# A change to a kernel

A Trainium2 kernel in raw Bass. Each change is traced through the code before it is run; then its result is given, and at the end why.

## The inputs

From the reference program:

~~~python
kernel_name = 'mk_xattn_ffn_d2_seqx_r4_e4c340'
~~~

The reference program's inputs, by name, type and shape:

~~~text
x: float32 [2, 512, 1024]
ctx_4096: float32 [2, 1024, 1024]
L0_xattn_x1_scale: float32 [1]
L0_xattn_x1_zp: float32 [1]
L0_xattn_x2_scale: float32 [1]
L0_xattn_x2_zp: float32 [1]
L0_ffn_gate_w: float32 [8, 1024]
L0_ffn_base_w: float32 [1024, 1024]
L0_ffn_base_b: float32 [1024]
L0_ffn_lora_A: float32 [8, 16, 1024]
L0_ffn_lora_B: float32 [8, 1024, 16]
L1_ffn_lora_A: float32 [8, 16, 1024]
L1_ffn_lora_B: float32 [8, 1024, 16]
L1_ffn_W: float32 [1024, 1024]
L1_ffn_bias: float32 [1024]
L1_ffn_lora_weights: float32 [8]
~~~

## The kernel

This version passes the check below. Parts that the changes do not touch are left out, as marked.

~~~python
from concourse import mybir
from contextlib import ExitStack
F32 = mybir.dt.float32
F32R = mybir.dt.float32r
BF16 = mybir.dt.bfloat16
U32 = mybir.dt.uint32
# ... lines 7 to 13 stand in the diff
    TILES = ROWS // P
    HALF = D // 2
# ... lines 16 to 21 stand in the diff
    QMAX = 255.0
    MID = 128.0
    MAGIC = 12582912.0
    QMM, FFN0, QK, PV, FFN1 = STAGES = range(5)
    JOBS = len(STAGES) * TILES
# ... lines 27 to 35 stand in the diff
    def rank(*stages):
        of = [n for n in range(N) if SEQ[n][1] in stages]
# ... lines 38 to 67 stand in the diff
                     ((b, FFN1, 1), lot("q2", b + 1, 6, 2) + lot("w0", b + 1, 0, 2)),
                     ((b, FFN1, 2), lot("w0", b + 1, 2, 3)), ((b, FFN1, 3), lot("w0", b + 1, 5, 3))]
        for j, lots in plan:
            window_units[POS[j]] += lots
    units = [u for n in range(N) for u in window_units[n]]
    unit_no = {u: i for i, u in enumerate(units)}
    es = ExitStack()
    with es:
        at = [(nc.sbuf_base + 31) // 32 * 32]
        size = {F32: 4, F32R: 4, BF16: 2, U32: 4}
        def place(name, shape, dt, over=None):
            if over is None:
                over = at[0]
                n = size[dt]
                for d in shape[1:]:
                    n *= d
                at[0] += (n + 31) // 32 * 32
            return nc.alloc_sbuf_tensor_at(name, shape, dt, offset=over), over
        x_sb, _ = place("x_sb", [P, TILES, D], F32)
        r0_hi, _ = place("r0_hi", [P, KT, D], F32R)
        r0_lo, _ = place("r0_lo", [P, KT, D], F32R)
        r1_hi, r1_hi_at = place("r1_hi", [P, KT, D], F32R)
        r1_lo, r1_lo_at = place("r1_lo", [P, KT, D], F32R)
        first_ctx, _ = place("first_ctx", [P, KT, D], F32, over=r1_hi_at)
        first_w0, _ = place("first_w0", [P, KT, D], F32, over=r1_lo_at)
        rt_hi, _ = place("rt_hi", [P, 2, KT, P], F32R)
        rt_lo, rt_lo_at = place("rt_lo", [P, 2, KT, P], F32R)
        q1_t = [place(f"q1_t{i}", [P, KT, P], BF16, over=rt_lo_at + i * KT * P * 4)[0] for i in range(2)]
        e_sb, e_at = place("e_sb", [P, TILES, D], F32)
        q2, _ = place("q2", [P, KT, D], BF16, over=e_at)
        rows, _ = place("rows", [P, D], F32)
        q1, _ = place("q1", [P, D], BF16)
        lowt_hi, _ = place("lowt_hi", [P, P], F32R)
# ... lines 101 to 108 stand in the diff
        bias, _ = place("bias", [P, D], F32)
        ident, _ = place("ident", [P, P], F32)
# ... lines 111 to 117 stand in the diff
        def cols(n=1):
            free[0] += n
            assert free[0] <= 112
# ... lines 121 to 124 left out
        row_f, col_f, col_add, d2 = cols(), cols(), cols(), cols()
        stats, mv = cols(12), cols(2 * TILES)
        var_eps, rstd = cols(TILES), cols(TILES)
        minus_half, coef, coef_raw = cols(), cols(), cols()
        q_scale, q_shift, q_mean, row_term = cols(), cols(), cols(), cols(TILES)
        neg_max, e_sum, e_inv = cols(2), cols(TILES), cols(TILES)
        top, gap, gap_exp, gap_den, top_w, idx_f = cols(8), cols(), cols(), cols(), cols(TOP), cols(TOP)
        expert_no, one_hot, expert_w = cols(EXPERTS), cols(TOP * EXPERTS), cols(EXPERTS)
        acc = es.enter_context(nc.psum_tensor("acc", [P, 2, D], F32))
        tp = es.enter_context(nc.psum_tensor("tp", [P, 2, HALF], F32))
        low_ps = es.enter_context(nc.psum_tensor("low_ps", [P, HALF], F32))
        lowt_ps = es.enter_context(nc.psum_tensor("lowt_ps", [P, HALF], F32))
        sem = lambda name: es.enter_context(nc.semaphore(name))
        scalars_in = sem("scalars_in")
        x_in = [sem(f"x_in{t}") for t in range(TILES)]
        first_ctx_in = [sem(f"first_ctx_in{k}") for k in range(KT)]
# ... lines 141 to 146 stand in the diff
        consts_ready = sem("consts_ready")
        pool_step = sem("pool_step")
        input_rstd_ready = sem("input_rstd_ready")
# ... lines 150 to 153 left out
        coef_ready = sem("coef_ready")
        input_var_ready = sem("input_var_ready")
        var_ready = sem("var_ready")
        rows_ready = sem("rows_ready")
        q1_ready = sem("q1_ready")
# ... lines 159 to 164 stand in the diff
        max_ready = sem("max_ready")
# ... lines 166 to 172 stand in the diff
        y1_ready = sem("y1_ready")
        row_term_ready = sem("row_term_ready")
        x_row_added = sem("x_row_added")
# ... lines 176 to 178 left out
        lowt_hi_done = sem("lowt_hi_done")
        tr_done = sem("tr_done")
        acc_done = sem("acc_done")
# ... lines 182 to 203 stand in the diff
                return POS[b - 1, FFN1, last] if b else None
            if m in ("v", "lora1a", "lora1b"):
                return POS[b, FFN0, last]
            if m == "w1":
                return POS[b, QK, last]
# ... lines 209 to 211 left out
        def _(sp):
            def load_x(t):
                sp.dma_start(x_sb[:, t, :], x[0, t * P:(t + 1) * P, :]).then_inc(x_in[t], 16)
            sp.dma_start(scalars, q_scalars.partition_broadcast(P)).then_inc(scalars_in, 16)
            load_x(0)
            for k in range(KT):
                sp.dma_start(first_ctx[:, k, :], ctx[0, k * P:(k + 1) * P, :]).then_inc(first_ctx_in[k], 16)
# ... lines 219 to 221 left out
            for k in range(KH):
                sp.dma_start(first_w0[:, k, :], w0_t[k * P:(k + 1) * P, :]).then_inc(first_w0_in[k], 16)
            sp.dma_start(coef_raw, lora_w).then_inc(coef_in, 16)
            sp.dma_start(gate_raw[:, :, :], gate_t).then_inc(gate_in, 16)
            for u in range(2):
                m, b, k = units[u]
                sp.dma_start(raw[:, u % RAW, :], unit_source(m, b, k)).then_inc(raw_in[u % RAW], 16)
            load_x(3)
            for k in range(KH, KT):
                sp.dma_start(first_w0[:, k, :], w0_t[k * P:(k + 1) * P, :]).then_inc(first_w0_in[k], 16)
# ... lines 232 to 237 stand in the diff
            steps = [0]
            def own(ins):
                steps[0] += 1
                ins.then_inc(pool_step, 1)
                pool.wait_ge(pool_step, steps[0])
# ... lines 243 to 248 left out
            for e in range(EXPERTS):
                last = nc.gpsimd.memset(expert_no[:, e:e + 1], float(e))
            own(last)
            nc.gpsimd.memset(top_w, 0.0).then_inc(consts_ready, 1)
            def inverse_deviation(n):
                _, s, t = SEQ[n]
                pool.wait_ge(input_var_ready if s == QMM else var_ready, norm_no(n) + 1)
                power = nc.gpsimd.tensor_tensor(out=rstd[:, t:t + 1], in0=var_eps[:, t:t + 1], in1=minus_half, op=ALU.pow)
                if s != QMM:
                    power.then_inc(rstd_ready, 1)
                    return
                own(power)
                if nth[QMM][n]:
                    pool.wait_ge(y1_ready, nth[QMM][n])
                own(nc.gpsimd.tensor_tensor(out=q_scale, in0=rstd[:, t:t + 1], in1=inv_s1, op=ALU.mult))
                own(nc.gpsimd.tensor_tensor(out=q_mean, in0=mv[:, 2 * t:2 * t + 1], in1=q_scale, op=ALU.mult))
                nc.gpsimd.tensor_tensor(out=q_shift, in0=z1, in1=q_mean, op=ALU.subtract).then_inc(input_rstd_ready, 1)
            def add_vector(n):
                _, s, t = SEQ[n]
                if s == QMM:
                    pool.wait_ge(x_row_added, nth[QMM][n] + 1)
                    pool.wait_ge(col_term_ready, SEQ[n][0] + 1)
                else:
                    pool.wait_ge(rows_ready, nth_float[n] + 1)
                    pool.wait_ge(bias_in, 16 * (2 * SEQ[n][0] + (1 if s == FFN0 else 2)))
                nc.gpsimd.tensor_tensor(out=x_sb[:, t, :], in0=x_sb[:, t, :], in1=(col_term if s == QMM else bias)[:, :],
                                        op=ALU.add).then_inc(x_added, 1)
# ... lines 276 to 281 stand in the diff
                    inverse_deviation(POS[b, NEXT_NORM[s], t])
                if n in nth_added:
                    add_vector(n)
                if n in NORM_X:
                    b, t = NORM_X[n]
                    inverse_deviation(POS[b, QMM, t])
        @block.vector
        def _(dve):
            steps = [0]
            def own(ins):
                steps[0] += 1
                ins.then_inc(dve_step, 1)
                dve.wait_ge(dve_step, steps[0])
            def norm_stats(n):
                _, s, t = SEQ[n]
                ready = input_var_ready if s == QMM else var_ready
                st = stats.rearrange("p (h c) -> p h c", h=2)
                nc.vector.bn_stats(out=st[:, 0, :], in_=x_sb[:, t, 0:HALF])
                own(nc.vector.bn_stats(out=st[:, 1, :], in_=x_sb[:, t, HALF:D]))
                own(nc.vector.bn_aggr(out=mv[:, 2 * t:2 * t + 2], in_=st))
                nc.vector.tensor_scalar(var_eps[:, t:t + 1], mv[:, 2 * t + 1:2 * t + 2], EPS, None,
                                        ALU.add).then_inc(ready, 1)
                dve.wait_ge(ready, norm_no(n) + 1)
            def round_q(dst, v):
                own(nc.vector.tensor_scalar(v, v, MAGIC, MAGIC, ALU.add, ALU.max))
                return nc.vector.tensor_scalar(dst, v, MAGIC + QMAX, MAGIC + MID, ALU.min, ALU.subtract)
            def make_rows(n):
                b, s, t = SEQ[n]
# ... lines 310 to 323 stand in the diff
                    nc.vector.tensor_scalar(rows[:, :], e_sb[:, t, :], e_inv[:, t:t + 1], None,
                                            ALU.mult).then_inc(rows_ready, 1)
                    return
                dve.wait_ge(rstd_ready, norm_no(n) + 1)
                nc.vector.tensor_scalar(rows[:, :], x_sb[:, t, :], mv[:, 2 * t:2 * t + 1], rstd[:, t:t + 1],
                                        ALU.subtract, ALU.mult).then_inc(rows_ready, 1)
            def split_low_half(n):
                for h in range(2):
                    ks = slice(h * KH, (h + 1) * KH)
                    dve.wait_ge(hi_done, 2 * n + h + 1)
                    nc.vector.tensor_tensor(out=rt_lo[:, n % 2, ks, :],
# ... lines 335 to 340 stand in the diff
                dve.wait_ge(unit_hi, u + 1)
                if m == "q2":
                    dve.wait_ge(rows_ready, nth_float[POS[b - 1, PV, k // 2]] + 1)
# ... lines 344 to 358 stand in the diff
                                        op=ALU.subtract).then_inc(first_lo, 1)
            def column_term(b):
                if b:
                    dve.wait_ge(x_added, nth_added[POS[b - 1, QMM, TILES - 1]] + 1)
                dve.wait_ge(colsum_done, b + 1)
                nc.vector.tensor_scalar(col_term[:, 0:HALF], low_ps[:, :], col_add, col_f, ALU.add, ALU.mult)
                nc.vector.tensor_scalar(col_term[:, HALF:D], lowt_ps[:, :], col_add, col_f, ALU.add,
                                        ALU.mult).then_inc(col_term_ready, 1)
            def take_sums(n):
# ... lines 368 to 370 left out
                if s == QK:
                    own(nc.vector.tensor_reduce(out=neg_max[:, 0:1], in_=a, axis=AX.X, op=ALU.max))
                    if nth[QK][n]:
                        dve.wait_ge(exp_done, nth[QK][n])
                    nc.vector.tensor_scalar(neg_max[:, 1:2], neg_max[:, 0:1], -1.0, None,
                                            ALU.mult).then_inc(max_ready, 1)
# ... lines 377 to 387 left out
            def invert_sum(n):
                t = SEQ[n][2]
                dve.wait_ge(exp_done, nth[QK][n] + 1)
                nc.vector.reciprocal(e_inv[:, t:t + 1], e_sum[:, t:t + 1]).then_inc(acc_free, 1)
# ... lines 392 to 404 stand in the diff
                nc.vector.tensor_tensor(out=gap, in0=top[:, 1:2], in1=top[:, 0:1], op=ALU.subtract).then_inc(gap_ready, 1)
                dve.wait_ge(gap_ready, nth[FFN0][n] + 1)
                own(nc.vector.tensor_copy(idx_f, idx[:, 0:TOP]))
                dve.wait_ge(gap_exp_ready, nth[FFN0][n] + 1)
# ... lines 409 to 415 left out
                own(nc.vector.tensor_tensor(out=expert_w, in0=one_hot[:, 0:EXPERTS], in1=one_hot[:, EXPERTS:], op=ALU.add))
                nc.vector.scalar_tensor_tensor(
                    out=low_s[:, :].rearrange("p (e r) -> p e r", e=EXPERTS),
                    in0=low[:, 0:ER].rearrange("p (e r) -> p e r", e=EXPERTS), scalar=SCALING,
# ... lines 420 to 426 stand in the diff
            nc.vector.reciprocal(inv_s1, s1)
            nc.vector.reciprocal(inv_s2, s2)
            nc.vector.tensor_scalar(d2, z2, -1.0, MID, ALU.mult, ALU.add)
            nc.vector.tensor_scalar(col_f, z1, -1.0, MID, ALU.mult, ALU.add)
# ... lines 431 to 433 left out
            nc.vector.tensor_scalar(col_add, d2, float(D), None, ALU.mult).then_inc(scalars_ready, 1)
            dve.wait_ge(scalars_ready, 1)
            dve.wait_ge(x_in[0], 16)
            norm_stats(POS[0, QMM, 0])
# ... lines 438 to 477 stand in the diff
                    norm_stats(POS[nb, QMM, nt])
            take_sums(N - 1)
        @block.scalar
        def _(act):
            def scale_rows(n):
                t = SEQ[n][2]
# ... lines 484 to 498 stand in the diff
                                     bias=row_term[:, t:t + 1]).then_inc(x_row_added, 1)
            def split_high_half(n):
                s = SEQ[n][1]
                for h in range(2):
                    ks = slice(h * KH, (h + 1) * KH)
                    act.wait_ge(tr_done, 2 * n + h + 1)
                    if s == QMM:
                        src = tp[:, h, 0:HALF // 2].bitcast(BF16).rearrange("p (k r) -> p k r", k=KH)
                        dst = q1_t[n % 2][:, ks, :]
                    else:
                        src = tp[:, h, :].rearrange("p (k r) -> p k r", k=KH)
                        dst = rt_hi[:, n % 2, ks, :]
                    nc.scalar.activation(dst, src, ACT.Copy).then_inc(hi_done, 1)
            def do_unit(u):
# ... lines 513 to 518 stand in the diff
                if m == "kt" and b == 0:
                    act.wait_ge(first_lo, 2 * KT)
                if m == "q2":
                    nc.scalar.activation(src, src, ACT.Identity, bias=z2, scale=inv_s2).then_inc(unit_hi, 1)
                    return
                hi, _ = unit_dest(m, k)
                if m == "lora1b":
                    act.wait_ge(coef_ready, 1)
                scale = coef if m == "lora1b" else 1.0
# ... lines 528 to 534 stand in the diff
            def exponentials(n):
                t = SEQ[n][2]
                act.wait_ge(max_ready, nth[QK][n] + 1)
                nc.scalar.activation(e_sb[:, t, :], acc[:, n % 2, :], ACT.Exp, bias=neg_max[:, 1:2],
                                     accum_out=e_sum[:, t:t + 1]).then_inc(exp_done, 1)
            def load_bias(b, s):
                if (b, s) != (0, FFN0):
                    last = (b - 1, FFN1, TILES - 1) if s == FFN0 else (b, FFN0, TILES - 1)
                    act.wait_ge(x_added, nth_added[POS[last]] + 1)
                act.dma_start(bias[:, :], (b0 if s == FFN0 else b1).partition_broadcast(P)).then_inc(bias_in, 16)
            def store(n):
# ... lines 546 to 565 stand in the diff
                        do, u = todo.pop(0)
# ... lines 567 to 595 stand in the diff
                act.wait_ge(out_done[t], 16 * BATCHES)
        @block.tensor
        def _(pe):
            def transposes(n):
                s = SEQ[n][1]
                if s == QMM:
                    pe.wait_ge(q1_ready, nth[QMM][n] + 1)
                else:
                    pe.wait_ge(rows_ready, nth_float[n] + 1)
                for h in range(2):
                    for i in range(KH):
                        k = h * KH + i
                        if s == QMM:
                            dst = tp[:, h, 0:HALF // 2].bitcast(BF16)[:, i * P:(i + 1) * P]
                            last = nc.tensor.transpose(dst, q1[:, k * P:(k + 1) * P], ident16[:, :])
                        else:
                            last = nc.tensor.transpose(tp[:, h, i * P:(i + 1) * P],
                                                       rows[:, k * P:(k + 1) * P], ident[:, :])
                    last.then_inc(tr_done, 1)
            def matrix_ready(s, b, k):
                if s == FFN0 and b == 0:
                    pe.wait_ge(first_lo, KT + k + 1)
                elif s == QMM and b == 0:
                    pe.wait_ge(first_lo, k + 1)
                else:
                    m = {QMM: "q2", FFN0: "w0", QK: "kt", PV: "v", FFN1: "w1"}[s]
                    pe.wait_ge(unit_lo, unit_no[m, b, k] + 1)
            def rows_split(n, h):
                if SEQ[n][1] == QMM:
# ... lines 625 to 695 stand in the diff
           L1_ffn_bias, L1_ffn_lora_weights):
    import numpy as np
    import concourse.bacc as bacc
    from concourse.bass_utils import run_bass_kernel_spmd
    P = 128
# ... lines 701 to 704 left out
    lora_a_t = lambda a: k_tiles(np.asarray(a).reshape(-1, a.shape[2]).T)
    lora_b_t = lambda a: c(np.asarray(a).transpose(0, 2, 1).reshape(-1, a.shape[1]))
    rank = L1_ffn_lora_A.shape[1]
    arrays = {
        "x": c(x), "ctx": c(ctx_4096), "ctx_t": c(np.asarray(ctx_4096).transpose(0, 2, 1)),
# ... lines 710 to 716 stand in the diff
    nc = bacc.Bacc("TRN2", target_bir_lowering=False, num_devices=1, dynamic_dma_scratch_size=1024)
    dram = {n: nc.dram_tensor(n, a.shape, mybir.dt.from_np(a.dtype), kind="ExternalInput").ap() for n, a in arrays.items()}
# ... lines 719 to 725 stand in the diff
~~~

## The check

Each version is built for the chip and then run in the instruction-level simulator with its race detector on. The run must end, and the outputs must be finite and agree with the reference within bounds. A version can fail by a data race, a semaphore race, a deadlock, NaN or inf, wrong values, a read of memory that it has not written, or a refusal by the build. The simulator fills memory that was never written with NaN and refuses most reads of bytes that still belong to an earlier tile. The race detector takes semaphore waits and drains, with what follows from them, as order. Queue order serves between TensorE's matmuls and transposes, except in the row-tile case below; on another engine it does not order a compute instruction's write after an earlier compute instruction's read, whatever the distance. It also counts as data races, when nothing orders them, two engines on one PSUM bank and 32-partition quadrant, reads included; two matmuls from different row tiles of one tiling mode into one bank and quadrant; and two Pool instructions in which different Q7 cores both read or both write the same 16 partitions, the cores being counted from each operand's start partition. A wait on an engine's compute instruction covers its earlier compute instructions. Most reads of SBUF or PSUM bytes last written under another tensor's name are refused, padding included.

## Change 1, to the kernel above

~~~diff
--- before.py
+++ after.py
@@ -7,7 +7,7 @@
 ALU = mybir.AluOpType
 ACT = mybir.ActivationFunctionType
 AX = mybir.AxisListType
-def two_layer_kernel(nc, x, ctx, ctx_t, q_scalars, gate_t, w0_t, b0, a0_t, bb0_t, a1_t, bb1_t, w1_t, b1, lora_w, out):
+def two_layer_kernel(nc, x, ctx, ctx_t, q_scalars, gate_t, w0_t, b0, a0_t, bb0_t, a1, bb1_t, w1_t, b1, lora_w, out):
     P = nc.NUM_PARTITIONS
     BATCHES, ROWS, D = x.shape
     KT = D // P
@@ -16,6 +16,7 @@
     KH = KT // 2
     EXPERTS, RANK = 8, 16
     ER = EXPERTS * RANK
+    LOW = ER + EXPERTS
     TOP = 2
     SCALING = 2.0
     EPS = 1e-5
@@ -27,9 +28,10 @@
     RAW = 3
     SEQ = []
     for b in range(BATCHES):
-        first = [(b, QMM, 0), (b, QMM, 1), (b, QMM, 2), (b, FFN0, 0), (b, FFN0, 1), (b, QMM, 3), (b, FFN0, 2), (b, FFN0, 3)]
+        first = [(b, QMM, 0), (b, QMM, 1), (b, QMM, 2), (b, FFN0, 0), (b, QMM, 3), (b, FFN0, 1), (b, FFN0, 2), (b, FFN0, 3)]
         if b:
-            first.insert(1, SEQ.pop())
+            first = [(b, QMM, 0), SEQ.pop(), (b, QMM, 1), (b, FFN0, 0), (b, QMM, 2), (b, FFN0, 1), (b, QMM, 3),
+                     (b, FFN0, 2), (b, FFN0, 3)]
         SEQ += first + [(b, s, t) for s in (QK, PV, FFN1) for t in range(TILES)]
     N = len(SEQ)
     POS = {j: n for n, j in enumerate(SEQ)}
@@ -38,30 +40,32 @@
         return {n: i for i, n in enumerate(of)}
     nth = {s: rank(s) for s in STAGES}
     nth_float = rank(FFN0, QK, PV, FFN1)
-    nth_lora = rank(FFN0, FFN1)
     nth_added = rank(QMM, FFN0, FFN1)
     nth_normed = rank(QMM, FFN0, PV)
-    has_lora = lambda s: s in (FFN0, FFN1)
     NEXT_NORM = {QMM: FFN0, FFN0: QK, PV: FFN1}
     PREV_SUM = {v: k for k, v in NEXT_NORM.items()}
     def norm_no(n):
         b, s, t = SEQ[n]
         return nth[QMM][n] if s == QMM else nth_normed[POS[b, PREV_SUM[s], t]]
     LOAD_X = {POS[j]: (b, t) for b in range(1, BATCHES) for t, j in enumerate(
-        [(b - 1, FFN1, 1), (b - 1, FFN1, 2), (b - 1, FFN1, 3), (b, QMM, 2)])}
+        [(b - 1, FFN1, 1), (b - 1, FFN1, 2), (b - 1, FFN1, 3), (b, FFN0, 0)])}
     NORM_X = {POS[j]: (b, t) for b in range(1, BATCHES) for t, j in enumerate(
-        [(b - 1, FFN1, 1), (b, QMM, 0), (b - 1, FFN1, 3), (b, FFN0, 0)])}
-    NORM_X |= {POS[0, QMM, 0]: (0, 2), POS[0, FFN0, 0]: (0, 3)}
+        [(b - 1, FFN1, 1), (b - 1, FFN1, 2), (b, QMM, 1), (b, QMM, 2)])}
+    NORM_X |= {POS[0, QMM, 2]: (0, 3)}
+    is_quant = lambda n: 0 <= n < N and SEQ[n][1] == QMM
+    MAKE_FIRST = [n + 1 if n + 1 < N and not is_quant(n) else None for n in range(N)]
+    MAKE_LAST = [n + 2 if n + 2 < N and is_quant(n + 1) else None for n in range(N)]
+    TRANSPOSE_AT = [KT - 2 if n == 0 else 0 if is_quant(n) else KH for n in range(N)]
     LOAD_BIAS = {POS[j]: (b, s) for b in range(BATCHES) for s, j in ((FFN0, (b, QMM, 1)), (FFN1, (b, QK, 0)))}
     def lot(m, b, first, count):
         return [(m, b, k) for k in range(first, first + count)]
     window_units = {n: [] for n in range(N)}
     first_units = {POS[0, QMM, 0]: [0], POS[0, QMM, 1]: [1], POS[0, QMM, 2]: [2], POS[0, FFN0, 0]: [3, 4, 5, 6, 7]}
     for b in range(BATCHES):
-        plan = [((b, QMM, 1), [("lora0a", b, 0)]), ((b, QMM, 2), [("lora0b", b, 0)]),
+        plan = [((b, QMM, 1), [("lora0a", b, 0), ("lora0b", b, 0)]),
                 ((b, FFN0, 1), lot("kt", b, 0, 3)), ((b, FFN0, 2), lot("kt", b, 3, 3)), ((b, FFN0, 3), lot("kt", b, 6, 2)),
                 ((b, QK, 0), lot("v", b, 0, 3)), ((b, QK, 1), lot("v", b, 3, 3)), ((b, QK, 2), lot("v", b, 6, 2)),
-                ((b, QK, 3), [("lora1a", b, 0), ("lora1b", b, 0)]),
+                ((b, QK, 3), [("lora1a", b, 0), ("lora1b", b, 0)] if b == 0 else []),
                 ((b, PV, 0), lot("w1", b, 0, 3)), ((b, PV, 1), lot("w1", b, 3, 3)), ((b, PV, 2), lot("w1", b, 6, 2))]
         if b + 1 < BATCHES:
             plan += [((b, PV, 3), lot("q2", b + 1, 0, 2)), ((b, FFN1, 0), lot("q2", b + 1, 2, 4)),
@@ -101,8 +105,7 @@
         lowt_lo, _ = place("lowt_lo", [P, P], F32R)
         low_s, _ = place("low_s", [P, ER], F32)
         raw, _ = place("raw", [P, RAW, D], F32)
-        a_hi, _ = place("a_hi", [P, KT, ER + EXPERTS], F32R)
-        a_lo, _ = place("a_lo", [P, KT, ER + EXPERTS], F32R)
+        a_parts, _ = place("a_parts", [P, KT, 2, LOW], F32R)
         bb_hi, _ = place("bb_hi", [P, D], F32R)
         bb_lo, _ = place("bb_lo", [P, D], F32R)
         col_term, _ = place("col_term", [P, D], F32)
@@ -111,7 +114,7 @@
         ident16, _ = place("ident16", [P, P], BF16)
         ones16, _ = place("ones16", [P, P], BF16)
         gate_raw, _ = place("gate_raw", [P, KT, EXPERTS], F32)
-        low, _ = place("low", [P, ER + EXPERTS], F32)
+        low, _ = place("low", [P, LOW], F32)
         small, _ = place("small", [P, 112], F32)
         idx, _ = place("idx", [P, 8], U32)
         free = [0]
@@ -141,6 +144,7 @@
         first_w0_in = [sem(f"first_w0_in{k}") for k in range(KT)]
         raw_in = [sem(f"raw_in{i}") for i in range(RAW)]
         coef_in = sem("coef_in")
+        folded_stored = sem("folded_stored")
         gate_in = sem("gate_in")
         bias_in = sem("bias_in")
         out_done = [sem(f"out_done{t}") for t in range(TILES)]
@@ -159,6 +163,7 @@
         lo_done = sem("lo_done")
         first_lo = sem("first_lo")
         unit_lo = sem("unit_lo")
+        folded = sem("folded")
         gate_lo = sem("gate_lo")
         acc_free = sem("acc_free")
         col_term_ready = sem("col_term_ready")
@@ -166,7 +171,7 @@
         gap_ready = sem("gap_ready")
         low_ready = sem("low_ready")
         lowt_lo_done = sem("lowt_lo_done")
-        act_step = sem("act_step")
+        table_loaded = sem("table_loaded")
         first_hi = sem("first_hi")
         unit_hi = sem("unit_hi")
         gate_hi = sem("gate_hi")
@@ -182,22 +187,28 @@
         low_done = sem("low_done")
         lowt_done = sem("lowt_done")
         colsum_done = sem("colsum_done")
+        fold_done = sem("fold_done")
         dest = {"kt": (r1_hi, r1_lo), "v": (r0_hi, r0_lo), "w1": (r1_hi, r1_lo), "w0": (r0_hi, r0_lo)}
         def unit_dest(m, k):
             if m in dest:
                 return dest[m][0][:, k, :], dest[m][1][:, k, :]
             if m in ("lora0a", "lora1a"):
-                return a_hi[:, :, 0:ER], a_lo[:, :, 0:ER]
+                return a_parts[:, :, 0, 0:ER], a_parts[:, :, 1, 0:ER]
             return bb_hi[:, :], bb_lo[:, :]
         def unit_raw(u):
             m, slot = units[u][0], raw[:, u % RAW, :]
             if m in ("lora0a", "lora1a"):
                 return slot.rearrange("p (k e) -> p k e", k=KT)
             return slot
+        w1_folded = nc.dram_tensor("w1_folded", [D, D], F32).ap()
+        def folds(m, b):
+            return m == "w1" and b == 0
         def unit_source(m, b, k):
             r = slice(k * P, (k + 1) * P)
+            if m == "w1" and b:
+                return w1_folded[r, :]
             return {"kt": ctx_t[b, r, :], "v": ctx[b, r, :], "q2": ctx[b, r, :], "w1": w1_t[r, :], "w0": w0_t[r, :],
-                    "lora0a": a0_t, "lora0b": bb0_t, "lora1a": a1_t, "lora1b": bb1_t}[m]
+                    "lora0a": a0_t, "lora0b": bb0_t, "lora1a": a1, "lora1b": bb1_t}[m]
         def last_reader(m, b):
             last = TILES - 1
             if m in ("lora0a", "lora0b", "kt"):
@@ -232,6 +243,9 @@
             for u, (m, b, k) in enumerate(units[2:], 2):
                 if u >= RAW:
                     sp.wait_ge(unit_lo, u - RAW + 1)
+                    om, ob, ok = units[u - RAW]
+                    if folds(om, ob):
+                        sp.wait_ge(folded_stored, 16 * (ok + 1))
                 sp.dma_start(raw[:, u % RAW, :], unit_source(m, b, k)).then_inc(raw_in[u % RAW], 16)
         @block.gpsimd
         def _(pool):
@@ -276,6 +290,7 @@
             pool.wait_ge(scalars_ready, 1)
             inverse_deviation(POS[0, QMM, 0])
             inverse_deviation(POS[0, QMM, 1])
+            inverse_deviation(POS[0, QMM, 2])
             for n in range(N):
                 if n and SEQ[n - 1][1] in NEXT_NORM:
                     b, s, t = SEQ[n - 1]
@@ -310,14 +325,14 @@
                 if s == QMM:
                     if nth[QMM][n]:
                         before = [m for m in range(n) if SEQ[m][1] == QMM][-1]
+                        dve.wait_ge(tr_done, 2 * before + 2)
                         dve.wait_ge(row_term_ready, nth[QMM][n])
-                        dve.wait_ge(tr_done, 2 * before + 2)
                     dve.wait_ge(y1_ready, nth[QMM][n] + 1)
                     round_q(q1[:, :], rows[:, :]).then_inc(q1_ready, 1)
                     return
                 if n:
                     if SEQ[n - 1][1] == QMM:
-                        dve.wait_ge(row_term_ready, nth[QMM][n - 1] + 1)
+                        dve.wait_ge(q1_ready, nth[QMM][n - 1] + 1)
                     else:
                         dve.wait_ge(tr_done, 2 * (n - 1) + 2)
                 if s == PV:
@@ -335,6 +350,14 @@
                                             in0=tp[:, h, :].rearrange("p (k r) -> p k r", k=KH),
                                             in1=rt_hi[:, n % 2, ks, :].bitcast(F32),
                                             op=ALU.subtract).then_inc(lo_done, 1)
+            def fold_unit(u):
+                m, b, k = units[u]
+                dve.wait_ge(raw_in[u % RAW], 16 * (u // RAW + 1))
+                dve.wait_ge(fold_done, k + 1)
+                for h, ps in enumerate((low_ps, lowt_ps)):
+                    part = raw[:, u % RAW, h * HALF:(h + 1) * HALF]
+                    both = nc.vector.tensor_tensor(out=part, in0=ps[:, :], in1=part, op=ALU.add)
+                both.then_inc(folded, 1)
             def do_unit(u):
                 m, b, k = units[u]
                 src = unit_raw(u)
@@ -344,15 +367,19 @@
                     round_q(q2[:, k, :], src).then_inc(unit_lo, 1)
                     return
                 hi, lo = unit_dest(m, k)
+                if m == "lora1a":
+                    dve.wait_ge(coef_in, 16)
+                    nc.vector.tensor_scalar(coef, coef_raw, SCALING, None, ALU.mult).then_inc(coef_ready, 1)
                 if m == "lora1b":
+                    dve.wait_ge(coef_ready, 1)
                     nc.vector.scalar_tensor_tensor(out=lo, in0=src, scalar=coef, in1=hi.bitcast(F32),
                                                    op0=ALU.mult, op1=ALU.subtract).then_inc(unit_lo, 1)
                 else:
                     nc.vector.tensor_tensor(out=lo, in0=src, in1=hi.bitcast(F32), op=ALU.subtract).then_inc(unit_lo, 1)
                 if m == "lora0a":
                     dve.wait_ge(gate_hi, b + 1)
-                    nc.vector.tensor_tensor(out=a_lo[:, :, ER:], in0=gate_raw[:, :, :],
-                                            in1=a_hi[:, :, ER:].bitcast(F32), op=ALU.subtract).then_inc(gate_lo, 1)
+                    nc.vector.tensor_tensor(out=a_parts[:, :, 1, ER:], in0=gate_raw[:, :, :],
+                                            in1=a_parts[:, :, 0, ER:].bitcast(F32), op=ALU.subtract).then_inc(gate_lo, 1)
             def do_first_unit(k):
                 dve.wait_ge(first_hi, KT + k + 1)
                 nc.vector.tensor_tensor(out=r0_lo[:, k, :], in0=first_w0[:, k, :], in1=r0_hi[:, k, :].bitcast(F32),
@@ -392,13 +419,11 @@
                 dve.wait_ge(acc_free, n + 1)
             def low_rank(n):
                 s = SEQ[n][1]
-                dve.wait_ge(low_done, nth_lora[n] + 1)
-                if nth_lora[n]:
-                    dve.wait_ge(lowt_done, nth_lora[n])
-                if s == FFN1:
-                    nc.vector.tensor_copy(low_s[:, :], low_ps[:, 0:ER]).then_inc(low_ready, 1)
-                    return
-                own(nc.vector.tensor_copy(low[:, :], low_ps[:, 0:ER + EXPERTS]))
+                dve.wait_ge(low_done, nth[FFN0][n] + 1)
+                if nth[FFN0][n]:
+                    dve.wait_ge(lowt_done, nth[FFN0][n])
+                own(nc.vector.tensor_copy(low[:, :], low_ps[:, LOW:2 * LOW]))
+                own(nc.vector.tensor_tensor(out=low[:, :], in0=low_ps[:, 0:LOW], in1=low[:, :], op=ALU.add))
                 logits = low[:, ER:]
                 own(nc.vector.max(out=top, in_=logits))
                 nc.vector.max_index(out=idx[:, :], in_max=top, in_values=logits)
@@ -420,7 +445,7 @@
                     in1=expert_w.unsqueeze(2).to_broadcast([P, EXPERTS, RANK]),
                     op0=ALU.mult, op1=ALU.mult).then_inc(low_ready, 1)
             def split_low_rank(n):
-                dve.wait_ge(lowt_hi_done, nth_lora[n] + 1)
+                dve.wait_ge(lowt_hi_done, nth[FFN0][n] + 1)
                 nc.vector.tensor_tensor(out=lowt_lo[:, :], in0=lowt_ps[:, 0:P], in1=lowt_hi[:, :].bitcast(F32),
                                         op=ALU.subtract).then_inc(lowt_lo_done, 1)
             dve.wait_ge(scalars_in, 16)
@@ -438,40 +463,54 @@
             for k in range(KT):
                 if k == 2:
                     make_rows(0)
-                if k == 5:
+                if k == 4:
                     dve.wait_ge(x_in[1], 16)
                     norm_stats(POS[0, QMM, 1])
+                if k == KT - 1:
+                    make_rows(1)
                 dve.wait_ge(first_hi, k + 1)
                 round_q(q2[:, k, :], first_ctx[:, k, :]).then_inc(first_lo, 1)
-            dve.wait_ge(coef_in, 16)
-            nc.vector.tensor_scalar(coef, coef_raw, SCALING, None, ALU.mult).then_inc(coef_ready, 1)
+            dve.wait_ge(x_in[2], 16)
+            norm_stats(POS[0, QMM, 2])
             dve.wait_ge(consts_ready, 1)
-            dve.wait_ge(coef_ready, 1)
             for n in range(N):
                 b, s, t = SEQ[n]
                 nxt = n + 1
-                todo = [(do_unit, unit_no[u]) for u in window_units[n]] + [(do_first_unit, k) for k in first_units.get(n, [])]
+                todo = [(do_first_unit, k) for k in first_units.get(n, [])]
+                for m, ub, k in window_units[n]:
+                    if folds(m, ub):
+                        todo.append((fold_unit, unit_no[m, ub, k]))
+                    todo.append((do_unit, unit_no[m, ub, k]))
                 def some(keep):
                     while len(todo) > keep:
                         do, u = todo.pop(0)
                         do(u)
+                if SEQ[n - 1] == (0, QMM, 0):
+                    column_term(0)
                 if n:
                     take_sums(n - 1)
-                if (s, t) == (QMM, 0):
+                if b and (s, t) == (QMM, 0):
                     column_term(b)
-                if nxt < N:
-                    make_rows(nxt)
-                if has_lora(s):
+                if MAKE_FIRST[n]:
+                    make_rows(MAKE_FIRST[n])
+                if s == FFN0:
                     some(max(len(todo) - 1, 0))
                     low_rank(n)
                 if n and SEQ[n - 1][1] == QK:
                     invert_sum(n - 1)
-                some(0 if n in first_units or len(todo) == 1 else len(todo) // 2)
+                if s == PV:
+                    some(max(len(todo) - 1, 0) if len(todo) < 3 else len(todo) - 1)
+                elif s != QMM:
+                    some(0 if n in first_units or len(todo) == 1 else len(todo) // 2)
                 if nxt < N and SEQ[nxt][1] != QMM:
                     split_low_half(nxt)
-                if has_lora(s):
+                if s == FFN0:
                     split_low_rank(n)
+                if MAKE_LAST[n] and is_quant(n):
+                    make_rows(MAKE_LAST[n])
                 some(0)
+                if MAKE_LAST[n] and not is_quant(n):
+                    make_rows(MAKE_LAST[n])
                 if n in NORM_X:
                     nb, nt = NORM_X[n]
                     dve.wait_ge(x_in[nt], 16 * (nb + 1))
@@ -484,15 +523,15 @@
                 act.wait_ge(input_rstd_ready, nth[QMM][n] + 1)
                 if n:
                     if SEQ[n - 1][1] == QMM:
-                        act.wait_ge(row_term_ready, nth[QMM][n - 1] + 1)
+                        act.wait_ge(q1_ready, nth[QMM][n - 1] + 1)
                     else:
                         act.wait_ge(tr_done, 2 * (n - 1) + 2)
                 nc.scalar.activation(rows[:, :], x_sb[:, t, :], ACT.Identity, bias=q_shift,
                                      scale=q_scale).then_inc(y1_ready, 1)
             def add_row_term(n):
                 t = SEQ[n][2]
-                act.wait_ge(q1_ready, nth[QMM][n] + 1)
-                nc.scalar.activation(rows[:, :], q1[:, :], ACT.Copy, scale=row_f,
+                act.wait_ge(tr_done, 2 * n + 2)
+                nc.scalar.activation(q1[:, :], q1[:, :], ACT.Copy, scale=row_f,
                                      accum_out=row_term[:, t:t + 1]).then_inc(row_term_ready, 1)
                 act.wait_ge(row_term_ready, nth[QMM][n] + 1)
                 nc.scalar.activation(x_sb[:, t, :], x_sb[:, t, :], ACT.Identity,
@@ -513,6 +552,9 @@
                 m, b, k = units[u]
                 src = unit_raw(u)
                 act.wait_ge(raw_in[u % RAW], 16 * (u // RAW + 1))
+                if folds(m, b):
+                    act.wait_ge(folded, k + 1)
+                    act.dma_start(w1_folded[k * P:(k + 1) * P, :], src).then_inc(folded_stored, 16)
                 reader = last_reader(m, b)
                 if reader is not None:
                     act.wait_ge(acc_done, reader + 1)
@@ -528,7 +570,7 @@
                 nc.scalar.activation(hi, src, ACT.Copy, scale=scale).then_inc(unit_hi, 1)
                 if m == "lora0a":
                     act.wait_ge(gate_in, 16)
-                    nc.scalar.activation(a_hi[:, :, ER:], gate_raw[:, :, :], ACT.Copy).then_inc(gate_hi, 1)
+                    nc.scalar.activation(a_parts[:, :, 0, ER:], gate_raw[:, :, :], ACT.Copy).then_inc(gate_hi, 1)
             def do_first_unit(k):
                 act.wait_ge(first_w0_in[k], 16)
                 nc.scalar.activation(r0_hi[:, k, :], first_w0[:, k, :], ACT.Copy).then_inc(first_hi, 1)
@@ -546,20 +588,23 @@
                 b, _, t = SEQ[n]
                 act.wait_ge(acc_free, n + 1)
                 act.dma_start(out[b, t * P:(t + 1) * P, :], x_sb[:, t, :]).then_inc(out_done[t], 16)
+            act.wait_ge(consts_ready, 1)
+            nc.scalar.activation(gap_exp, minus_half, ACT.Exp).then_inc(table_loaded, 1)
             act.wait_ge(scalars_ready, 1)
             for k in range(KT):
                 if k == 1:
                     scale_rows(0)
                 if k == 5:
                     split_high_half(0)
+                    add_row_term(0)
+                if k == 6:
+                    scale_rows(1)
                 act.wait_ge(first_ctx_in[k], 16)
                 nc.scalar.activation(first_ctx[:, k, :], first_ctx[:, k, :], ACT.Identity, bias=z2,
                                      scale=inv_s2).then_inc(first_hi, 1)
-            add_row_term(0)
             for n in range(N):
                 b, s, t = SEQ[n]
                 nxt = n + 1
-                to_quant = nxt < N and SEQ[nxt][1] == QMM
                 todo = [(do_unit, unit_no[u]) for u in window_units[n]] + [(do_first_unit, k) for k in first_units.get(n, [])]
                 def some(keep):
                     while len(todo) > keep:
@@ -567,29 +612,33 @@
                         do(u)
                 if n and SEQ[n - 1][1] == QK:
                     exponentials(n - 1)
-                if to_quant:
-                    scale_rows(nxt)
+                if MAKE_FIRST[n] and is_quant(MAKE_FIRST[n]):
+                    scale_rows(MAKE_FIRST[n])
                 if n and SEQ[n - 1][1] == FFN1:
                     store(n - 1)
-                if has_lora(s):
+                if s == FFN0:
                     some(max(len(todo) - 1, 0))
-                if s == FFN0:
                     act.wait_ge(gap_ready, nth[FFN0][n] + 1)
                     nc.scalar.activation(gap_exp, gap, ACT.Exp).then_inc(gap_exp_ready, 1)
-                some(0 if n in first_units or len(todo) == 1 else len(todo) // 2)
+                if s == PV:
+                    some(max(len(todo) - 1, 0) if folds("w1", b) else len(todo) // 2)
+                elif s != QMM:
+                    some(0 if n in first_units or len(todo) == 1 else len(todo) // 2)
                 if nxt < N:
                     split_high_half(nxt)
-                if to_quant:
-                    add_row_term(nxt)
+                    if is_quant(nxt):
+                        add_row_term(nxt)
                 if n in LOAD_BIAS:
                     load_bias(*LOAD_BIAS[n])
                 if n in LOAD_X:
                     lb, lt = LOAD_X[n]
                     act.wait_ge(out_done[lt], 16 * lb)
                     act.dma_start(x_sb[:, lt, :], x[lb, lt * P:(lt + 1) * P, :]).then_inc(x_in[lt], 16)
-                if has_lora(s):
-                    act.wait_ge(lowt_done, nth_lora[n] + 1)
+                if s == FFN0:
+                    act.wait_ge(lowt_done, nth[FFN0][n] + 1)
                     nc.scalar.activation(lowt_hi[:, :], lowt_ps[:, 0:P], ACT.Copy).then_inc(lowt_hi_done, 1)
+                if MAKE_LAST[n] and is_quant(MAKE_LAST[n]):
+                    scale_rows(MAKE_LAST[n])
                 some(0)
             store(N - 1)
             for t in range(TILES):
@@ -625,71 +674,86 @@
                     pe.wait_ge(hi_done, 2 * n + h + 1)
                 else:
                     pe.wait_ge(lo_done, 2 * nth_float[n] + h + 1)
-            def column_sums(b):
+            def column_sums(b, k):
                 for h, dst in enumerate((low_ps, lowt_ps)):
-                    for k in range(KT):
-                        if h == 0:
-                            matrix_ready(QMM, b, k)
-                        last = nc.tensor.matmul(dst[:, :], ones16[:, :], q2[:, k, h * HALF:(h + 1) * HALF],
-                                                start=(k == 0), stop=(k == KT - 1))
-                last.then_inc(colsum_done, 1)
+                    last = nc.tensor.matmul(dst[:, :], ones16[:, :], q2[:, k, h * HALF:(h + 1) * HALF],
+                                            start=(k == 0), stop=(k == KT - 1))
+                if k == KT - 1:
+                    last.then_inc(colsum_done, 1)
             PASSES = ((0, 0), (0, 1), (1, 0))
+            def fold(k):
+                if k == 0:
+                    pe.wait_ge(unit_lo, unit_no["lora1b", 0, 0] + 1)
+                else:
+                    pe.wait_ge(folded, k)
+                for h, dst in enumerate((low_ps, lowt_ps)):
+                    for i, (l, r) in enumerate(PASSES):
+                        last = nc.tensor.matmul(dst[:, :], a_parts[:, k, l, 0:P], (bb_hi, bb_lo)[r][:, h * HALF:(h + 1) * HALF],
+                                                start=(i == 0), stop=(i == 2))
+                last.then_inc(fold_done, 1)
             pe.wait_ge(consts_ready, 1)
             transposes(0)
             for n in range(N):
                 b, s, t = SEQ[n]
                 p = n % 2
-                if (s, t) == (QMM, 0):
-                    column_sums(b)
+                if b and (s, t) == (QMM, 0):
+                    for k in range(KT):
+                        matrix_ready(QMM, b, k)
+                        column_sums(b, k)
                 left = (rt_hi, rt_lo)
                 right = {FFN0: (r0_hi, r0_lo), QK: (r1_hi, r1_lo), PV: (r0_hi, r0_lo), FFN1: (r1_hi, r1_lo)}.get(s)
-                lora_left, lora_right = (a_hi, a_lo), (bb_hi, bb_lo)
+                to_fold = [k for m, ub, k in window_units[n] if folds(m, ub)]
                 rows_split(n, 0)
                 if n >= 2:
                     pe.wait_ge(acc_free, n - 1)
-                if has_lora(s):
-                    rows_split(n, 1)
-                    if t == 0:
-                        m = "lora0" if s == FFN0 else "lora1"
-                        pe.wait_ge(unit_lo, unit_no[m + "a", b, 0] + 1)
-                        pe.wait_ge(unit_lo, unit_no[m + "b", b, 0] + 1)
-                        pe.wait_ge(gate_lo, b + 1)
-                    if n and (SEQ[n - 1][1:] == (QMM, 0) or SEQ[n] == (0, FFN0, 0)):
-                        pe.wait_ge(col_term_ready, SEQ[n - 1][0] + 1)
-                    width = ER + EXPERTS if s == FFN0 else ER
-                    for k in range(KT):
-                        for i, (l, r) in enumerate(PASSES):
-                            last = nc.tensor.matmul(low_ps[:, 0:width], left[l][:, p, k, :], lora_left[r][:, k, 0:width],
-                                                    start=(k == 0 and i == 0), stop=(k == KT - 1 and i == 2))
-                    last.then_inc(low_done, 1)
                 for k in range(KT):
+                    if k == TRANSPOSE_AT[n] and n + 1 < N:
+                        rows_split(n, 1)
+                        transposes(n + 1)
                     if k == KH:
                         rows_split(n, 1)
-                        if n + 1 < N:
-                            transposes(n + 1)
                     if t == 0:
                         matrix_ready(s, b, k)
-                    end = k == KT - 1 and not has_lora(s)
                     if s == QMM:
+                        if n == 0:
+                            column_sums(b, k)
                         for h in range(2):
                             last = nc.tensor.matmul(acc[:, p, h * HALF:(h + 1) * HALF], q1_t[p][:, k, :],
-                                                    q2[:, k, h * HALF:(h + 1) * HALF], start=(k == 0), stop=end)
+                                                    q2[:, k, h * HALF:(h + 1) * HALF], start=(k == 0), stop=(k == KT - 1))
                         continue
+                    if to_fold and k % 3 == 0:
+                        fold(to_fold.pop(0))
+                    end = k == KT - 1 and s != FFN0
                     for i, (l, r) in enumerate(PASSES):
                         for h in range(2):
                             last = nc.tensor.matmul(acc[:, p, h * HALF:(h + 1) * HALF], left[l][:, p, k, :],
                                                     right[r][:, k, h * HALF:(h + 1) * HALF],
                                                     start=(k == 0 and i == 0), stop=(end and i == 2))
-                    if has_lora(s) and k == KT - 2:
-                        pe.wait_ge(low_ready, nth_lora[n] + 1)
+                    if s == FFN0 and k == 1:
+                        rows_split(n, 1)
+                        if t == 0:
+                            pe.wait_ge(unit_lo, unit_no["lora0a", b, 0] + 1)
+                            pe.wait_ge(gate_lo, b + 1)
+                            pe.wait_ge(col_term_ready, b + 1)
+                        for kk in range(KT):
+                            nc.tensor.matmul(low_ps[:, 0:2 * LOW], rt_hi[:, p, kk, :],
+                                             a_parts[:, kk, :, :].rearrange("p c e -> p (c e)"),
+                                             start=(kk == 0), stop=False)
+                            low_last = nc.tensor.matmul(low_ps[:, 0:LOW], rt_lo[:, p, kk, :], a_parts[:, kk, 0, :],
+                                                        start=False, stop=(kk == KT - 1))
+                        low_last.then_inc(low_done, 1)
+                    if s == FFN0 and k == KT - 2:
+                        pe.wait_ge(low_ready, nth[FFN0][n] + 1)
                         nc.tensor.transpose(lowt_ps[:, 0:P], low_s[:, :], ident[:, :]).then_inc(lowt_done, 1)
-                if has_lora(s):
-                    pe.wait_ge(lowt_lo_done, nth_lora[n] + 1)
+                if s == FFN0:
+                    if t == 0:
+                        pe.wait_ge(unit_lo, unit_no["lora0b", b, 0] + 1)
+                    pe.wait_ge(lowt_lo_done, nth[FFN0][n] + 1)
                     lt = (lowt_hi, lowt_lo)
                     for i, (l, r) in enumerate(PASSES):
                         for h in range(2):
                             last = nc.tensor.matmul(acc[:, p, h * HALF:(h + 1) * HALF], lt[l][:, :],
-                                                    lora_right[r][:, h * HALF:(h + 1) * HALF], start=False, stop=(i == 2))
+                                                    (bb_hi, bb_lo)[r][:, h * HALF:(h + 1) * HALF], start=False, stop=(i == 2))
                 last.then_inc(acc_done, 1)
 def kernel(x, ctx_4096, L0_xattn_x1_scale, L0_xattn_x1_zp, L0_xattn_x2_scale, L0_xattn_x2_zp, L0_ffn_gate_w,
            L0_ffn_base_w, L0_ffn_base_b, L0_ffn_lora_A, L0_ffn_lora_B, L1_ffn_lora_A, L1_ffn_lora_B, L1_ffn_W,
@@ -710,7 +774,7 @@
         "q_scalars": np.concatenate([L0_xattn_x1_scale, L0_xattn_x1_zp, L0_xattn_x2_scale, L0_xattn_x2_zp]),
         "gate_t": k_tiles(np.asarray(L0_ffn_gate_w).T), "w0_t": c(np.asarray(L0_ffn_base_w).T), "b0": c(L0_ffn_base_b),
         "a0_t": lora_a_t(L0_ffn_lora_A), "bb0_t": lora_b_t(L0_ffn_lora_B),
-        "a1_t": lora_a_t(L1_ffn_lora_A), "bb1_t": lora_b_t(L1_ffn_lora_B),
+        "a1": c(np.asarray(L1_ffn_lora_A).reshape(-1, L1_ffn_lora_A.shape[2])), "bb1_t": lora_b_t(L1_ffn_lora_B),
         "w1_t": c(np.asarray(L1_ffn_W).T), "b1": c(L1_ffn_bias),
         "lora_w": c(np.repeat(np.asarray(L1_ffn_lora_weights), rank).reshape(-1, 1)),
     }
@@ -719,7 +783,7 @@
     out = nc.dram_tensor("out", arrays["x"].shape, mybir.dt.float32, kind="ExternalOutput").ap()
     g = dram["gate_t"].rearrange("p (k e) -> p k e", e=L0_ffn_gate_w.shape[0])
     two_layer_kernel(nc, dram["x"], dram["ctx"], dram["ctx_t"], dram["q_scalars"], g,
-                     dram["w0_t"], dram["b0"], dram["a0_t"], dram["bb0_t"], dram["a1_t"], dram["bb1_t"], dram["w1_t"],
+                     dram["w0_t"], dram["b0"], dram["a0_t"], dram["bb0_t"], dram["a1"], dram["bb1_t"], dram["w1_t"],
                      dram["b1"], dram["lora_w"], out)
     got = run_bass_kernel_spmd(nc, [arrays], core_ids=[0])
     return got.results[0]["out"]
~~~

### Trace

1. The hunks in order.
- Signature: `a1_t` becomes `a1`, untransposed. `LOW = ER + EXPERTS` = 136.
- SEQ, LOAD_X and NORM_X are reordered. MAKE_FIRST, MAKE_LAST and TRANSPOSE_AT set when rows are made and when transposes issue.
- Units: lora1a/lora1b only at b = 0.
- `a_hi`/`a_lo` merge into `a_parts` [P, KT, 2, LOW], the same bytes.
- Semaphores: new `folded_stored`, `folded`, `table_loaded`, `fold_done`; `act_step` goes.
- New DRAM tensor `w1_folded`. SP waits on `folded_stored` before it reuses a raw slot.
- Pool: a third early `inverse_deviation`.
- DVE: changed waits in make_rows, new fold_unit, coef moved into lora1a, low_rank summed from two column ranges, new loop order.
- ACT: add_row_term writes q1 in place, an early Exp, a DMA to `w1_folded`.
- PE: column_sums per k, fold(k), FFN0 low-rank product moved to k = 1, none for FFN1.

2. Sequence by hand, TILES = 4, KT = 8. For b = 0: n = 0 Q0, 1 Q1, 2 Q2, 3 F0, 4 Q3, 5 F1. MAKE_LAST[0] = 2, MAKE_LAST[1] = 3, MAKE_FIRST[3] = 4, MAKE_LAST[3] = 5, MAKE_FIRST[5] = 6; rows 0 and 1 are made in the preamble. Each row set is made once. At a later batch, FFN1 tile 2 makes Q0 and then FFN1 tile 3; that tile makes Q1 and then F0. Complete.

3. Can the preamble lock? DVE `make_rows(1)` at k = 7 needs `y1_ready` 2, `tr_done` 2 and `row_term_ready` 1. ACT runs `add_row_term(0)` at k = 5 after `tr_done` 2, and `scale_rows(1)` at k = 6 after `input_rstd_ready` 2. Pool gets its variance from DVE at k = 4. PE's transposes(0) need q1_ready 1, from DVE at k = 2. PE transposes(1) at k = 6 of n = 0, after hi_done 2, and needs q1_ready 2. No cycle.

4. Are rows and q1 overwritten early? `add_row_term` no longer touches rows; it rewrites q1 after `tr_done`, 2n+2. The next round_q into q1 waits both `tr_done` and `row_term_ready`. Rows after a QMM step are guarded by `q1_ready`, posted by the last reader of rows. The accumulator adds fp32 results, as the Trainium skill's activation-table page states, so a bf16 main output does not alter row_term. Closed.

5. FFN0 low-rank: `low_ps[:, 0:2 * LOW]` is 272 fp32 columns, 1088 of 2048 bytes. The kk = 0 matmul with start clears the bank and writes all 272; later ones carry start=False. Columns 0:136 get hi*hi + lo*hi, columns 136:272 hi*lo. DVE copies the second range to SBUF and adds the first, with one PSUM input. Values agree. Column sums use the same bank earlier; `pe.wait_ge(col_term_ready, b + 1)` closes that.

6. Fold arithmetic: a1 is [128 er, 1024], viewed as k by 128. `a_parts[:, k, l, 0:P]` is [er, d], so the product with bb is [d, out], the layout of w1_t. bb is scaled by coef in both hi and lo. `coef_ready` is posted by DVE in lora1a, before ACT's lora1b needs it. Is a_parts still read by FFN0? ACT waits for the last FFN0 `acc_done` first. Correct values.

7. Fold scheduling in PV0: PE fold(0) at k = 0, fold(1) at k = 3 waiting `folded` 1, fold(2) at k = 6 waiting `folded` 2. DVE runs fold_unit(0) before `split_low_half(nxt)`. ACT does one unit after `folded` 1, then split_high_half. The transposes at k = 4 feed it. DVE then does do_unit(0) and fold_unit(1), so PE gets `folded` 2. PV2 has two units and the same shape. No cycle.

8. PSUM in fold: both banks are read by DVE after `fold_done` k+1, and the next fold waits `folded` k+1. fold(0) follows the FFN0 waits on low_ready and lowt_lo_done. Column sums of the next batch wait on q2 `unit_lo`, later on DVE than fold 7. Ordered.

9. Early Exp: minus_half is written before `consts_ready`, which ACT waits for. gap_exp is not read by others until a later ACT write is posted. Harmless.

10. DMA store: `act.dma_start(w1_folded[...], src).then_inc(folded_stored, 16)` for k = 0..7, all on one semaphore. The reuse of a slot waits `sp.wait_ge(folded_stored, 16 * (ok + 1))`. Can DMA k+1 be in flight while SP waits for DMA k?

11. Units w1_0, w1_1, w1_2 use three raw slots. Their loads wait on `unit_lo` of a v unit, lora1a and lora1b, never on `folded_stored`. ACT issues store 0 after `folded` 1 and store 1 after `folded` 2. `folded` 2 follows DVE fold_unit(1), which waits raw_in and `fold_done` 2; PE fold(1) waits `folded` 1. Nothing in that chain waits for store 0, nor for SP's wait at 16. Store 2 likewise needs only `folded` 3.

12. So SP's wait at 16, before loading w1_3 into the slot of w1_0, has stores 0, 1 and 2 all unordered with it. The Trainium skill's DMA page says the engines finish independently, that completion is not FIFO per issuing engine, and that two DMAs in flight on one semaphore can meet a wait before the first has landed; it asks for one semaphore per slot in flight. Part of store 0's 16 and part of store 1's can sum to 16.

13. Do other lines order it? Other repeated DMA semaphores are kept apart: `raw_in[u % RAW]` per slot with a load only after its unit is consumed, `x_in[t]`, `first_ctx_in[k]`, `out_done[t]`. `bias_in` is shared, but each new load waits `x_added`, which follows the earlier wait on bias_in. `folded_stored` has no such link. PE spaces fold(0) and fold(1) three k steps apart, so store 0 may end first in time, but that is not a semaphore order.

14. DRAM reads of `w1_folded` at b >= 1 come after SP has waited 16 * 8 = 128, which is all eight stores; that one is sound. The raw overwrite behind the ambiguous wait is a possible data race, a consequence of the same semaphore.

15. Weighed: arithmetic, PSUM order and scheduling hold. The one fault found is `folded_stored`: three stores may be outstanding while SP waits for the first, and the wait can be met by different increments. It arises at the first fold window whatever the data. Remaining doubt is whether the detector takes stores on one queue as ordered. Forecast: a semaphore race.

Verdict before the run: it fails with a semaphore race (chance of passing: 24 in 100).

### Result

The version failed with a semaphore race.

~~~text
SemaphoreRace: Activation (I-1851) increments semaphore 125:folded_stored from 16 to 32 and is not ordered after SP (I-151)'s wait for it >= 16, which can be met by Activation (I-1842) (incremented it to 16) and also by this update: on hardware the wait may pass after either.
~~~

## Trying a fix

Step 12 found this. Activation (I-1842) raises folded_stored to 16, Activation (I-1851) from 16 to 32, and SP (I-151) is the unordered wait for 16. The repair must give every store that can be outstanding together its own semaphore; RAW of them suffice.

~~~diff
--- before.py
+++ after.py
@@ -145,5 +145,5 @@
         raw_in = [sem(f"raw_in{i}") for i in range(RAW)]
         coef_in = sem("coef_in")
-        folded_stored = sem("folded_stored")
+        folded_stored = [sem(f"folded_stored{i}") for i in range(RAW)]
         gate_in = sem("gate_in")
         bias_in = sem("bias_in")
@@ -246,5 +246,5 @@
                     om, ob, ok = units[u - RAW]
                     if folds(om, ob):
-                        sp.wait_ge(folded_stored, 16 * (ok + 1))
+                        sp.wait_ge(folded_stored[ok % RAW], 16 * (ok // RAW + 1))
                 sp.dma_start(raw[:, u % RAW, :], unit_source(m, b, k)).then_inc(raw_in[u % RAW], 16)
         @block.gpsimd
@@ -555,5 +555,5 @@
                 if folds(m, b):
                     act.wait_ge(folded, k + 1)
-                    act.dma_start(w1_folded[k * P:(k + 1) * P, :], src).then_inc(folded_stored, 16)
+                    act.dma_start(w1_folded[k * P:(k + 1) * P, :], src).then_inc(folded_stored[k % RAW], 16)
                 reader = last_reader(m, b)
                 if reader is not None:
~~~

Store k + 3 needs `folded` k + 4, hence `raw_in` of a load SP issued after waiting for store k, so each semaphore has one store outstanding. SP still waits for all eight stores before any `w1_folded` load. Two semaphores are added to a numbering that reached at least 125, below 256. No wait is added, so no new cycle. The main risk is a later race or value fault that the stopped run hid. Chance of passing: 80 in 100.

The patched version passed the check.

The pass confirms that a semaphore per slot orders every wait on `folded_stored`; the patched version was not run on a chip. It cures the fault and gives up no overlap: no wait is added and the folding stays. Separate semaphores are not the only repair, as the word "must" above suggests: a wait on Activation for store k before it issues store k + 1 would also order the increments, but it would keep the stores from overlapping. Indexing by `k % RAW` fits because the eight w1 units of batch 0 are consecutive, so k and k + 3 share a raw slot. The printed code shows no other place to mend.

## Why change 1 failed

The rule comes from the message and from the DMA page of the Trainium skill: two DMAs in flight on one semaphore can fill a wait early. Before the change nothing was stored from a raw slot, so `unit_lo` alone guarded its reuse. A chip would be exposed: SP could overwrite w1_0's slot while part of store 0 is outstanding, spoiling the folded rows read later (not run).

The trace in hindsight. Steps 11 and 12 decided it and hold: three slots let store 1 be issued with no link to SP's wait. The result settles step 15's doubt: queue order between the stores did not satisfy the checker. The data race of step 14 is the same fault's consequence, and the patched version does not have it. Step 9 rests on left-out lines for the write of `minus_half` and the readers of `gap_exp`.

To carry over. When a change adds repeated DMAs that increment one semaphore, check for each intermediate wait whether the next DMA is ordered after that wait, or after the increments that the wait counts. If it is ordered after neither, as in a slot ring with several DMAs in flight, either add such an order or use one semaphore per slot, as the DMA page says.
